# A change to a kernel

A Trainium2 kernel in Tile for eight cores. Each change is traced through the code before it is run; then its result is given, and at the end why.

## The inputs

From the reference program:

~~~python
kernel_name = 'mk_xattn_ffn_d1_seqx_r4_c04711'
~~~

The reference program's inputs, by name, type and shape, before any split over the cores:

~~~text
x: bfloat16 [4, 512, 256]
ctx_1024: bfloat16 [4, 512, 256]
L0_xattn_Wq: bfloat16 [256, 256]
L0_xattn_bq: bfloat16 [256]
L0_xattn_Wk: bfloat16 [256, 256]
L0_xattn_bk: bfloat16 [256]
L0_xattn_Wv: bfloat16 [256, 256]
L0_xattn_bv: bfloat16 [256]
L0_xattn_Wo: bfloat16 [256, 256]
L0_xattn_bo: bfloat16 [256]
L0_ffn_w1: bfloat16 [1024, 256]
L0_ffn_b1: bfloat16 [1024]
L0_ffn_w2: bfloat16 [256, 1024]
L0_ffn_b2: bfloat16 [256]
~~~

## The kernel

This version passes the check below.

~~~python
import numpy as np
import concourse.bass as bass
import concourse.tile as tile
from concourse import mybir
from concourse.libnrt import (
    PhysicalAddress,
    get_dma_mask_from_physical,
    logical_to_physical_core_id,
)
from concourse.kernels.custom_comms.operand import DstId, remote_transfer
BF = mybir.dt.bfloat16
FP16 = mybir.dt.float16
F32 = mybir.dt.float32
ALU = mybir.AluOpType
ACT = mybir.ActivationFunctionType
AX = mybir.AxisListType
ENG = mybir.EngineType
ALL8 = ("core_a", "core_b", "hbm")
L = 512
MAGIC = 1536.0
def input_shard_spec():
    batch = (("core_a", "core_b"), None, None)
    return {
        "x": batch,
        "ctx_1024": batch,
        "L0_xattn_Wq": ("hbm", None),
        "L0_xattn_bq": ("hbm",),
        "L0_xattn_Wk": ("hbm", None),
        "L0_xattn_bk": ("hbm",),
        "L0_xattn_Wv": ("hbm", None),
        "L0_xattn_bv": ("hbm",),
        "L0_ffn_w1": (ALL8, None),
        "L0_ffn_w2": (None, ALL8),
    }
def _tables():
    p = np.arange(128)
    m = np.arange(128)
    fwd = np.zeros((128, 2, 2, 2, 128))
    for tt in range(2):
        t = (2 * p + tt)[:, None]
        for par in range(2):
            ang = 2 * np.pi * (((2 * m + par)[None, :] * t) % L) / L
            fwd[:, tt, par, 0] = np.cos(ang)
            fwd[:, tt, par, 1] = np.sin(ang)
        fwd[:, tt, 0, 1, 0] = (-1.0) ** t[:, 0]
    fwd /= 16.0
    inv = np.zeros((128, 2, 3, 256))
    tau = np.arange(256)[None, :]
    for par in range(2):
        ang = 2 * np.pi * (((2 * m + par)[:, None] * tau) % L) / L
        inv[:, 0, par] = 2 * np.cos(ang)
        inv[:, 1, par] = 2 * np.sin(ang)
    inv[0, 0, 0] = 1.0
    inv[0, 1, 0] = (-1.0) ** tau[0]
    inv[:, :, 2] = -inv[:, :, 1]
    ident = np.eye(128)
    head = (p[:, None] // 16 == np.arange(8)[None, :]).astype(float)
    ind = np.zeros((128, 4, 32))
    ind[:, 0] = np.concatenate([head, head, head, head], 1)
    ind[:, 1] = np.concatenate([head, -head, head, -head], 1)
    ind[:, 2:4] = -ind[:, 0:2]
    dm = np.zeros((128, 16))
    for h in range(8):
        dm[h, h] = dm[8 + h, h] = 0.5
        dm[h, 8 + h] = 0.5
        dm[8 + h, 8 + h] = -0.5
    row = np.zeros((128, 128))
    row[0, 0] = L / 16.0
    f16 = np.float16
    sel = np.zeros((128, 128))
    for h in range(8):
        sel[h, h::8] = 1.0
    e0 = np.zeros((128, 128))
    e0[0] = 1.0
    cst = np.concatenate([ident, np.zeros((128, 128)), ind.reshape(128, 128), dm, row, sel, e0], 1).astype(f16)
    cst[:, 128:256] = (np.eye(128).astype(np.uint16) * 0x3F80).view(f16)
    return fwd.reshape(128, 1024).astype(f16), inv.reshape(128, 1536).astype(f16), cst
def kernel(tc, ins, outs):
    nc = tc.nc
    with (
        tc.sbuf_pool(name="sb", bufs=1) as sb,
        tc.psum_pool(name="psA", bufs=2) as psA,
        tc.psum_pool(name="psB", bufs=3) as psB,
        tc.psum_pool(name="psC", bufs=2) as psC,
        tc.psum_pool(name="psF", bufs=1) as psF,
        tc.manual_schedule(engines={ENG.PE, ENG.DVE, ENG.Activation, ENG.Pool}),
    ):
        _body(tc, nc, ins, outs, sb, psA, psB, psC, psF)
def _body(tc, nc, ins, outs, sb, psA, psB, psC, psF):
    out = outs[0]
    fwd_np, inv_np, cst_np = _tables()
    fwd_d = nc.inline_tensor(fwd_np, name="dft_fwd")
    inv_d = nc.inline_tensor(inv_np, name="dft_inv")
    cst_d = nc.inline_tensor(cst_np, name="consts")
    NC = cst_np.shape[1]
    x_d, ctx_d = ins["x"], ins["ctx_1024"]
    V, S, G, T = nc.vector, nc.scalar, nc.gpsimd, nc.tensor
    def row(ap):
        return ap.unsqueeze(0)
    def t(shape, dt, name):
        return sb.tile(shape, dt, name=name)
    def pa(shape, dt, name):
        return psA.tile(shape, dt, name=name, tag="A")
    def pb(shape, dt, name):
        return psB.tile(shape, dt, name=name, tag="B")
    def pcc(shape, dt, name):
        return psC.tile(shape, dt, name=name, tag="C")
    x_sb = t([128, 4, 256], BF, "x_sb")
    c_sb = t([128, 4, 256], BF, "c_sb")
    fwd = t([128, 2, 2, 2, 128], FP16, "fwd")
    inv = t([128, 2, 3, 256], FP16, "inv")
    cst = t([128, NC], FP16, "cst")
    wkq = t([128, 2, 256], BF, "wkq")
    wv = t([128, 256], BF, "wv")
    wo = t([128, 2, 256], BF, "wo")
    w12 = t([128, 2, 256], BF, "w12")
    bqk = t([128, 3, 128], BF, "bqk")
    b2 = t([128, 256], BF, "b2")
    bo = t([128, 256], BF, "bo")
    b1 = t([128, 1024], BF, "b1")
    xo = t([128, 2, 256], BF, "xo")
    def half(ap, h):
        return ap[0, h * 256 : (h + 1) * 256, :].rearrange("(p t) d -> p (t d)", t=2)
    def hv(tl, h):
        return tl[:, 2 * h : 2 * h + 2, :].rearrange("p t d -> p (t d)")
    dma = nc.sync.dma_start
    dma(hv(x_sb, 0), half(x_d, 0))
    dma(hv(x_sb, 1), half(x_d, 1))
    dma(
        c_sb[:].rearrange("p (h t) d -> p h (t d)", h=2),
        ctx_d[0, :, :].rearrange("(h p t) d -> p h (t d)", h=2, t=2),
    )
    dma(fwd[:].rearrange("p a b c d -> p (a b c d)"), fwd_d[:, :])
    dma(w12[:, 0], ins["L0_ffn_w1"][:, :])
    dma(w12[:, 1].rearrange("p (t f) -> p t f", t=2), ins["L0_ffn_w2"][:, :].rearrange("(t p) f -> p t f", p=128))
    dma(cst[:], cst_d[:, :])
    dma(wkq[:, 0], ins["L0_xattn_Wk"][:, :])
    dma(wkq[:, 1], ins["L0_xattn_Wq"][:, :])
    dma(wv[:], ins["L0_xattn_Wv"][:, :].rearrange("(h k) d -> k h d", k=16))
    dma(wo[:], ins["L0_xattn_Wo"][:, :].rearrange("(t p) c -> p t c", p=128))
    dma(bqk[:, 1, :], row(ins["L0_xattn_bk"][:]).broadcast_to([128, 128]))
    dma(bqk[:, 0, :], row(ins["L0_xattn_bq"][:]).broadcast_to([128, 128]))
    dma(bqk[:, 2, :], row(ins["L0_xattn_bv"][:]).broadcast_to([128, 128]))
    dma(inv[:].rearrange("p a b c -> p (a b c)"), inv_d[:, :])
    pid = nc.sync.partition_id()
    dma(xo[:], x_d[0, bass.ds((pid % 2) * 256, 256), :].rearrange("(t p) d -> p t d", p=128))
    dma(bo[:], row(ins["L0_xattn_bo"][:]).broadcast_to([128, 256]))
    dma(b1[:], row(ins["L0_ffn_b1"][:]).broadcast_to([128, 1024]))
    id16 = cst[:, 0:128]
    ident = cst[:, 128:256].bitcast(BF)
    ind = cst[:, 256:384].rearrange("p (a b) -> p a b", a=4)
    dmask = cst[0:16, 384:400]
    dc0 = cst[:, 400:528]
    sel = cst[0:16, 528:656]
    ones0 = cst[:, 656:784]
    zf = t([128, 512], BF, "zf")
    V.memset(zf[:], 0.0)
    eps = t([128, 1], F32, "eps")
    V.memset(eps[:], 1e-5)
    warm = t([128, 1], F32, "warm")
    S.preload_act_table_set("natural_log_exp_and_others")
    ones_f = t([128, 128], F32, "ones_f")
    G.memset(ones_f[:], 1.0 / (1024 * 256))
    mcol = t([128, 1], BF, "mcol")
    G.memset(mcol[:], -1.0 / 256)
    self_ = t([16, 128], F32, "self")
    mhalf = t([128, 1], F32, "mhalf")
    G.memset(mhalf[:], -0.5)
    half_ = t([128, 1], F32, "half")
    G.memset(half_[:], 0.5)
    pf = psF.tile([128, 512], F32, name="pf")
    def fill(n, cols=512):
        for _ in range(n):
            T.matmul(pf[:, 0:cols], lhsT=zf[:, 0:128], rhs=zf[:, 0:cols], start=True, stop=True)
    absall = t([128, 8, 2], F32, "absall")
    wall = [t([128, 8, 256], BF, f"wall{k}") for k in range(2)]
    oall = t([128, 2, 2, 128], FP16, "oall")
    yall = t([128, 2, 8, 256], BF, "yall")
    cm = tc.collective(
        replica_groups=[list(range(8))],
        shared_outs=[absall[:], wall[0][:], wall[1][:], oall[:], yall[:]],
        sems=12,
    )
    cc = cm.__enter__()
    s_abs, l_own, *rest = cc.sems
    s_w, s_pair, s_y = rest[0:2], rest[2:4], (rest[4:7], rest[7:10])
    groups = (((1, 2, 3), (4, 5), (6, 7)), ((1,), (2, 3, 4, 5), (6, 7)))
    st = t([128, 4, 6], F32, "st")
    mv = t([128, 4, 2], F32, "mv")
    lnv = t([128, 4], F32, "lnv")
    rstd = t([128, 4], F32, "rstd")
    V.bn_stats(st[:, 0, :], x_sb[:, 0, :])
    V.bn_stats(st[:, 1, :], x_sb[:, 1, :])
    V.bn_aggr(mv[:, 0, :], st[:, 0, :])
    V.bn_aggr(mv[:, 1, :], st[:, 1, :])
    V.bn_stats(st[:, 2, :], x_sb[:, 2, :])
    V.bn_stats(st[:, 3, :], x_sb[:, 3, :])
    V.bn_aggr(mv[:, 2, :], st[:, 2, :])
    V.bn_aggr(mv[:, 3, :], st[:, 3, :])
    for hh in range(2):
        r = slice(2 * hh, 2 * hh + 2)
        S.activation(lnv[:, r], mv[:, r, 1], ACT.Ln, bias=eps[:])
        S.activation(rstd[:, r], lnv[:, r], ACT.Exp, scale=-0.5)
    ce = t([128, 2, 256], FP16, "ce")
    cd = t([128, 2, 256], FP16, "cd")
    G.tensor_tensor(ce[:], c_sb[:, 0:2, :], c_sb[:, 2:4, :], ALU.add)
    G.tensor_tensor(cd[:, 1], c_sb[:, 1, :], c_sb[:, 3, :], ALU.subtract)
    G.dma_start(out=b2[:], in_=row(ins["L0_ffn_b2"][:]).broadcast_to([128, 256]))
    xn = t([128, 4, 256], FP16, "xn")
    for i in range(4):
        if i == 2:
            V.tensor_tensor(cd[:, 0], c_sb[:, 0, :], c_sb[:, 2, :], ALU.subtract)
        V.tensor_scalar(xn[:, i, :], x_sb[:, i, :], mv[:, i, 0:1], rstd[:, i : i + 1], ALU.subtract, ALU.mult)
    xe = t([128, 2, 256], FP16, "xe")
    xd = t([128, 2, 256], FP16, "xd")
    V.tensor_tensor(xe[:], xn[:, 0:2, :], xn[:, 2:4, :], ALU.add)
    V.tensor_tensor(xd[:], xn[:, 0:2, :], xn[:, 2:4, :], ALU.subtract)
    part = t([128, 2], F32, "part")
    junk = t([128, 256], BF, "junk")
    S.activation(junk[:], w12[:, 0], ACT.Abs, accum_out=part[:, 0:1])
    S.activation(junk[:], w12[:, 1], ACT.Abs, accum_out=part[:, 1:2])
    inc = cc.remote_dma_broadcast_einops(absall[:], part[:], remote_sem=s_abs, repeat="R p f -> S p R f", local_sem=l_own)
    def dft_part(pp, par, src):
        for dt_ in range(2):
            for tt in range(2):
                T.matmul(
                    pp[dt_][:, :, par, :],
                    lhsT=src[:, tt, dt_ * 128 : (dt_ + 1) * 128],
                    rhs=fwd[:, tt, par, :, :],
                    start=tt == 0,
                    stop=tt == 1,
                )
    wT = t([128, 3, 2, 128], BF, "wT")
    fill(10)
    cfp = [pb([128, 2, 2, 128], F32, f"cf_ps{d}") for d in range(2)]
    xfp = [[p([128, 2, 128], F32, f"xf_ps{cs}{d}") for d, p in enumerate(ps)] for cs, ps in enumerate(((pcc, pcc), (pb, pa)))]
    dft_part(cfp, 0, ce)
    dft_part(cfp, 1, cd)
    ps = pa([128, 3, 2, 128], BF, "ps_wT")
    for k in range(2):
        for d in range(2):
            T.transpose(ps[:, k, d, :], wkq[:, k, d * 128 : (d + 1) * 128], ident)
    def dft_x(par, src):
        for cs in range(2):
            for d in range(2):
                for tt in range(2):
                    T.matmul(
                        xfp[cs][d][:, par, :],
                        lhsT=src[:, tt, d * 128 : (d + 1) * 128],
                        rhs=fwd[:, tt, par, cs, :],
                        start=tt == 0,
                        stop=tt == 1,
                    )
    dft_x(0, xe)
    dft_x(1, xd)
    cf = t([128, 2, 2, 2, 128], FP16, "cf")
    S.copy(cf[:, 0], cfp[0][:])
    S.copy(wT[:, 0:2], ps[:, 0:2])
    V.tensor_copy(cf[:, 1], cfp[1][:])
    cc.wait_inc(s_abs, inc, acquire=[absall[:]])
    xf = t([128, 2, 2, 2, 128], FP16, "xf")
    tot = t([128, 2], F32, "tot")
    V.tensor_reduce(tot[:], absall[:].rearrange("p r k -> p k r"), AX.X, ALU.add)
    for cs in range(2):
        S.copy(xf[:, 0, cs], xfp[cs][0][:])
        V.tensor_copy(xf[:, 1, cs], xfp[cs][1][:])
    def proj(f, k, cs, p):
        for dt_ in range(2):
            T.matmul(
                p[:],
                lhsT=wT[:, k, dt_, :],
                rhs=f[:, dt_, cs],
                start=dt_ == 0,
                stop=dt_ == 1,
            )
            if dt_ == 0 and cs == 0:
                T.matmul(
                    p[:, 0, 0:1],
                    lhsT=bqk[:, 1 - k, :],
                    rhs=dc0[:, 0:1],
                    start=False,
                    stop=False,
                    skip_group_check=True,
                )
    wop = t([128, 2, 256], BF, "wop")
    for j in range(2):
        for ct in range(2):
            G.tensor_copy(
                wop[:, j, ct * 128 : (ct + 1) * 128].rearrange("p (k h) -> p k h", h=8),
                wo[:, j, ct * 128 : (ct + 1) * 128].rearrange("p (h k) -> p k h", k=16),
            )
    K = t([128, 2, 2, 128], FP16, "K")
    KX = t([128, 2, 128], FP16, "KX")
    G.memset(K[:, 1, 0, 0:1], 0.0)
    kf = [pb([128, 2, 128], F32, f"kf{cs}") for cs in range(2)]
    qf = [pcc([128, 2, 128], F32, f"qf{cs}") for cs in range(2)]
    def flat(ap):
        return ap.rearrange("p a b -> p (a b)")
    proj(cf, 0, 0, kf[0])
    proj(cf, 0, 1, kf[1])
    proj(xf, 1, 0, qf[0])
    for d in range(2):
        T.transpose(ps[:, 2, d, :], wv[:, d * 128 : (d + 1) * 128], ident)
    proj(xf, 1, 1, qf[1])
    pm = pa([128, 2], F32, "pm")
    T.matmul(pm[:], lhsT=ones_f[:], rhs=tot[:], start=True, stop=True)
    S.copy(K[:, 0], kf[0][:])
    S.copy(flat(K[:, 1])[:, 1:256], flat(kf[1][:])[:, 1:256])
    S.copy(KX[:, 0, 0:1], kf[1][:, 0, 0:1])
    S.copy(wT[:, 2], ps[:, 2])
    G.tensor_copy(flat(KX[:])[:, 1:256], flat(K[:, 0])[:, 1:256])
    qs = t([128, 2, 128], FP16, "qs")
    P1 = t([128, 2, 2, 128], FP16, "P1")
    P2 = t([128, 2, 2, 128], FP16, "P2")
    V.tensor_tensor(P1[:, 0], qf[0][:], K[:, 0], ALU.mult)
    S.copy(qs[:], qf[0][:])
    mw = t([128, 4], F32, "mw")
    V.tensor_scalar(mw[:, 0:2], pm[:], 1e-5, None, ALU.max)
    V.tensor_tensor(P1[:, 1], qf[1][:], K[:, 1], ALU.mult)
    V.tensor_tensor(P2[:, 1], qf[1][:], KX[:], ALU.mult)
    V.tensor_tensor(P2[:, 0], qs[:], K[:, 1], ALU.mult)
    vf = [pb([128, 2, 128], F32, f"vf{cs}") for cs in range(2)]
    for cs in range(2):
        for par in range(2):
            dc = cs == 0 and par == 0
            for dt_ in range(2):
                T.matmul(
                    vf[cs][:, par, :],
                    lhsT=cf[:, dt_, cs, par, :],
                    rhs=wT[:, 2, dt_, :],
                    start=dt_ == 0,
                    stop=dt_ == 1 and not dc,
                )
            if dc:
                T.matmul(
                    vf[cs][:, par, :],
                    lhsT=dc0,
                    rhs=bqk[:, 2, :].rearrange("p (h k) -> p k h", k=16),
                    start=False,
                    stop=True,
                )
    Vv = t([128, 2, 2, 128], FP16, "Vv")
    VX = t([128, 2, 128], FP16, "VX")
    S.copy(Vv[:, 0], vf[0][:])
    S.copy(flat(Vv[:, 1]), flat(vf[1][:]))
    S.copy(VX[:], vf[0][:])
    S.copy(VX[0:1, 0, :], vf[1][0:1, 0, :])
    S.copy(Vv[0:1, 1, 0, :], zf[0:1, 0:128])
    SC = 256.0 / (L * 16)
    gt = t([128, 2, 256], BF, "gt")
    lt = t([128, 2, 256], BF, "lt")
    qw = t([128, 2, 256], BF, "qw")
    def below(k):
        V.tensor_scalar(lt[:, k], w12[:, k], thr[:, 2 + k : 3 + k], None, ALU.is_lt)
    def above(k):
        V.tensor_scalar(gt[:, k], w12[:, k], thr[:, k : k + 1], None, ALU.is_gt)
    thr = t([128, 4], F32, "thr")
    G.tensor_scalar(thr[:, 0:2], mw[:, 0:2], 0.5, None, ALU.mult)
    G.tensor_scalar(thr[:, 2:4], mw[:, 0:2], -0.5, None, ALU.mult)
    G.tensor_scalar(lt[:, 1], w12[:, 1], thr[:, 3:4], None, ALU.is_lt)
    Psb = t([128, 2, 2, 32], FP16, "Psb")
    pP = [pa([128, 2, 32], F32, f"pP{cs}") for cs in range(2)]
    for cs, P in ((0, P1), (1, P2)):
        for par in range(2):
            for j in range(2) if cs == 0 else (1, 0):
                T.matmul(
                    pP[cs][:, par, :],
                    lhsT=P[:, j, par, :],
                    rhs=ind[:, par + (2 if cs and j == 0 else 0), :],
                    start=j == cs,
                    stop=j == 1 - cs,
                )
    corr = pa([32, 256], F32, "corr")
    order = [(0, 0), (0, 1), (1, 0), (1, 1)]
    V.tensor_scalar(Psb[:, 0], pP[0][:], SC, None, ALU.mult)
    V.tensor_scalar(Psb[:, 1], pP[1][:], SC, None, ALU.mult)
    below(0)
    above(0)
    idQ = t([128, 128], FP16, "idQ")
    V.tensor_scalar(idQ[:], id16, 127.0, None, ALU.mult)
    V.tensor_copy(self_[:], sel)
    G.tensor_tensor(qw[:, 0], gt[:, 0], lt[:, 0], ALU.subtract)
    G.tensor_scalar(gt[:, 1], w12[:, 1], thr[:, 1:2], None, ALU.is_gt)
    G.tensor_tensor(qw[:, 1], gt[:, 1], lt[:, 1], ALU.subtract)
    xb = t([128, 2, 256], F32, "xb")
    xm = t([128, 2], F32, "xm")
    xc0 = t([128, 2, 256], FP16, "xc0")
    for n, (cs, par) in enumerate(order):
        T.matmul(corr[:], lhsT=Psb[:, cs, par, :], rhs=inv[:, cs, par, :], start=n == 0, stop=n == 3)
    v16 = t([32, 16], F32, "v16")
    v8 = t([32, 8], F32, "v8")
    V.max(v16[:, 0:8], corr[:])
    swap = [(i ^ 8) for i in range(32)]
    nown = t([32, 1], F32, "nown")
    V.tensor_scalar(nown[:], v16[:, 0:1], -1.0, None, ALU.mult)
    V.stream_shuffle(v16[:, 8:16], v16[:, 0:8], swap)
    nb = t([32, 1], F32, "nb")
    V.tensor_reduce(nb[:], v16[:], AX.X, ALU.max, negate=True)
    V.max(v8[:], v16[:])
    pwo = pcc([128, 2, 256], BF, "pwo")
    pwm = pcc([128, 2], F32, "pwm")
    for ct in range(2):
        for j in range(2):
            T.transpose(pwo[:, ct, j * 128 : (j + 1) * 128], wop[:, j, ct * 128 : (ct + 1) * 128], ident)
    for ct in range(2):
        for j in range(2):
            T.matmul(pwm[:, ct : ct + 1], lhsT=wop[:, j, ct * 128 : (ct + 1) * 128], rhs=mcol[:], start=j == 0, stop=j == 1)
    fill(1)
    pw = [pb([128, 2, 128], BF, f"pw{k}") for k in range(2)]
    def turn_w(k):
        for d in range(2):
            T.transpose(pw[k][:, d, :], qw[:, k, d * 128 : (d + 1) * 128], ident)
    turn_w(0)
    fill(3)
    Ex = t([16, 256], FP16, "Ex")
    S.activation(Ex[:], corr[0:16, :], ACT.Exp, bias=nown[0:16, :])
    shift = t([16, 1], F32, "shift")
    S.activation(shift[:], v16[0:16, 0:1], ACT.Exp, bias=nb[0:16, :])
    dm = t([16, 16], FP16, "dm")
    S.activation(dm[:], dmask, ACT.Copy, scale=shift[:])
    qwT = t([128, 2, 256], BF, "qwT")
    S.copy(qwT[:, 0], pw[0][:].rearrange("p a b -> p (a b)"))
    inc = cc.remote_dma_broadcast_einops(
        wall[0][:], qwT[:, 0], remote_sem=s_w[0], repeat="R p f -> S p R f", local_sem=l_own
    )
    E6 = t([16, 6], F32, "E6")
    ssum = t([16, 1], F32, "ssum")
    S.activation(E6[:], v8[0:16, 0:6], ACT.Exp, bias=nb[0:16, :], accum_out=ssum[:])
    woT = t([128, 2, 256], BF, "woT")
    S.copy(woT[:], pwo[:])
    W = t([16, 256], FP16, "W")
    V.scalar_tensor_tensor(W[:], corr[0:16, :], v8[0:16, 5:6], Ex[:], ALU.is_ge, ALU.mult)
    def residual(i):
        V.scalar_tensor_tensor(xb[:, i], xo[:, i], 1.0, bo[:], ALU.mult, ALU.add, accum_out=xm[:, i : i + 1])
    residual(0)
    pW = pa([128, 2, 16], F32, "pW")
    for tt in range(2):
        T.matmul(pW[:, tt, :], lhsT=W[:].rearrange("h (p t) -> h t p", t=2)[:, tt, :], rhs=dm[:], start=True, stop=True)
    fill(1)
    WT = t([128, 2, 16], FP16, "WT")
    V.tensor_copy(WT[:], pW[:])
    residual(1)
    V.tensor_scalar(xm[:], xm[:], -1.0 / 256, None, ALU.mult)
    pF = pb([128, 2, 2, 8], F32, "pF")
    for cs in range(2):
        for par in range(2):
            for tt in range(2):
                T.matmul(
                    pF[:, cs, par, :],
                    lhsT=fwd[:, tt, par, cs, :],
                    rhs=WT[:, tt, par * 8 : par * 8 + 8],
                    start=tt == 0,
                    stop=tt == 1,
                )
    turn_w(1)
    S.copy(qwT[:, 1], pw[1][:].rearrange("p a b -> p (a b)"))
    woC = t([128, 2, 256], FP16, "woC")
    wom = t([128, 2], F32, "wom")
    S.copy(wom[:], pwm[:])
    for ct in range(2):
        S.activation(woC[:, ct], pwo[:, ct], ACT.Identity, bias=wom[:, ct : ct + 1])
    for i in range(2):
        S.activation(xc0[:, i], xb[:, i], ACT.Identity, bias=xm[:, i : i + 1])
    prs = pa([128, 1], F32, "prs")
    T.matmul(prs[:], lhsT=self_[:], rhs=ssum[:], start=True, stop=True)
    fill(3)
    Fs = t([128, 2, 2, 8], FP16, "Fs")
    V.tensor_copy(Fs[:], pF[:])
    PA = t([128, 2, 2, 128], FP16, "PA")
    PB = t([128, 2, 2, 128], FP16, "PB")
    RI = t([128, 2, 2, 128], FP16, "RI")
    def hk(ap):
        return ap.rearrange("p a (k h) -> p a k h", h=8)
    def bc(cs):
        return Fs[:, cs].unsqueeze(2).broadcast_to([128, 2, 16, 8])
    V.tensor_tensor(hk(PA[:, 0]), hk(Vv[:, 0]), bc(0), ALU.mult)
    V.tensor_tensor(hk(PB[:, 0]), hk(Vv[:, 1]), bc(1), ALU.mult)
    G.tensor_tensor(hk(PB[:, 1]), hk(VX[:]), bc(1), ALU.mult)
    cc.remote_dma_broadcast_einops(
        wall[1][:], qwT[:, 1], remote_sem=s_w[1], repeat="R p f -> S p R f", local_sem=l_own
    )
    rc = t([128, 1], F32, "rc")
    V.reciprocal(rc[:], prs[:])
    V.tensor_tensor(RI[:, 0], PA[:, 0], PB[:, 0], ALU.subtract)
    V.tensor_tensor(hk(PA[:, 1]), hk(Vv[:, 1]), bc(0), ALU.mult)
    V.tensor_tensor(RI[:, 1], PA[:, 1], PB[:, 1], ALU.add)
    woQ = t([128, 2, 256], FP16, "woQ")
    V.reciprocal(mw[:, 3:4], mw[:, 0:1])
    V.tensor_scalar(woQ[:], woC[:], 127.0, None, ALU.mult)
    V.tensor_scalar(mw[:, 2:3], mw[:, 3:4], ((1.0 + 1e-5) / 256) ** 0.5, None, ALU.mult)
    osb = t([128, 2, 2, 128], FP16, "osb")
    po = [[pool([128, 128], F32, f"po{i}{hf}") for hf, pool in enumerate((pcc, pb))] for i in range(2)]
    for cs in range(2):
        for i in range(2):
            for hf in range(2):
                for par in range(2):
                    T.matmul(
                        po[i][hf][:],
                        lhsT=RI[:, cs, par, :],
                        rhs=inv[:, cs, par + (hf if par else 0), i * 128 : (i + 1) * 128],
                        start=cs + par == 0,
                        stop=cs + par == 2,
                    )
    for i in range(2):
        V.tensor_scalar(osb[:, i, 0], po[i][0][:], rc[:], None, ALU.mult)
        S.activation(osb[:, i, 1], po[i][1][:], ACT.Copy, scale=rc[:])
        for arm in tc.SwitchCoreId([ENG.Pool], n=128):
            me = arm.logical % 8
            node = arm.node_id_4 & 1
            transfers = []
            taken = 0
            for hf in (0, 1):
                pd = logical_to_physical_core_id(arm.logical - me % 2 + hf, node, trn_type="TRN2")
                to = PhysicalAddress.from_phys(pd)
                free = get_dma_mask_from_physical(arm.pa.phys, pd) & ~taken
                eng = [e for e in range(16) if free >> e & 1][:8]
                mask = sum(1 << e for e in eng)
                taken |= mask
                assert len(eng) == 8
                transfers.append(
                    remote_transfer(
                        dst_ids=[DstId(rid=to.rid, pnc=to.pnc)],
                        dma_engine_mask=mask,
                        remote_sem=s_pair[i].sem,
                        src=osb[:, i, hf],
                        dst=oall[:, i, me % 2],
                    )
                )
            cc.remote_dma_fused(transfers, local_sem=l_own)
        cc.wait_inc(s_pair[i], 16, acquire=[oall[:, i]])
    cc.wait_inc(
        l_own,
        3 * G.remote_dma_broadcast_local_sem_inc + 32,
        acquire_for_writing=[part[:], qwT[:], osb[:]],
        block_collective=True,
    )
    for k in range(2):
        cc.wait_inc(s_w[k], inc, acquire=[wall[k][:]])
    S.preload_act_table_set("gelu_and_others")
    xc = [pcc([128, 257], F32, f"xc{i}") for i in range(2)]
    xs = [pb([128, 257], F32, f"xs{i}") for i in range(2)]
    xr = pb([128, 2, 256], F32, "xr")
    VS = ((1.0 + 1e-5) / 256) ** 0.5 / 127
    for i in range(2):
        V.memset(xs[i][:, 256:257], 1e-10)
        V.memset(xc[i][:, 256:257], 1e-5 / VS)
    def head(p, i, eye):
        T.matmul(p[:, 0:256], lhsT=eye, rhs=xc0[:, i, :], start=True, stop=False)
    def heads(p, i, w):
        for s in range(2):
            T.matmul(p[:, 0:256], lhsT=oall[:, i, s, :], rhs=w[:, s, :], start=False, stop=s == 1)
    for i in range(2):
        head(xs[i], i, id16)
        head(xc[i], i, idQ[:])
    for i in range(2):
        heads(xs[i], i, woC)
        heads(xc[i], i, woQ)
    def rows(i, parts):
        for k in parts:
            if k < 2:
                T.matmul(xr[:, i], lhsT=ones0, rhs=(bo, b2)[k][:], start=k == 0, stop=False)
            elif k == 2:
                T.matmul(xr[:, i], lhsT=ident, rhs=xo[:, i, :], start=False, stop=False)
            else:
                T.matmul(xr[:, i], lhsT=oall[:, i, k - 3, :], rhs=woT[:, k - 3, :], start=False, stop=k == 4)
    rows(0, range(5))
    xqT = t([128, 2, 2, 128], BF, "xqT")
    x1b = t([128, 2, 256], F32, "x1b")
    xsq = t([128, 257], BF, "xsq")
    mx = [t([128, 8], F32, f"mx_{i}") for i in range(2)]
    q16 = [t([128, 256], FP16, f"q16_{i}") for i in range(2)]
    dg = t([128, 128], BF, "dg")
    xq = t([128, 256], BF, "xq")
    def var(i):
        S.activation(xsq[:], xc[i][:], ACT.Square, scale=mw[:, 2:3], accum_out=mx[i][:, 1:2])
        G.tensor_tensor(mx[i][:, 3:4], mx[i][:, 1:2], half_[:], ALU.pow)
    def amax(i):
        V.tensor_reduce(mx[i][:, 4:5], xs[i][:], AX.X, ALU.max, apply_absolute_value=True)
    def inv_amax(i):
        V.reciprocal(mx[i][:, 5:6], mx[i][:, 4:5])
    def quant(i):
        V.tensor_scalar(q16[i][:], xc[i][:, 0:256], mx[i][:, 5:6], MAGIC, ALU.mult, ALU.add)
    def bias_scale(i):
        V.tensor_scalar(dg[:], ident, mx[i][:, 3:4], mx[i][:, 5:6], ALU.mult, ALU.mult)
    def inv_rms(i):
        V.reciprocal(mx[i][:, 7:8], mx[i][:, 3:4])
    def deq(i):
        V.tensor_tensor(mx[i][:, 6:7], mx[i][:, 4:5], mx[i][:, 7:8], ALU.mult)
    px = [pa([128, 2, 128], (FP16, BF)[i], f"px_{i}") for i in range(2)]
    def turn(i):
        for d in range(2):
            T.transpose(px[i][:, d, :], (q16[0], xq)[i][:, d * 128 : (d + 1) * 128], (id16, ident)[i])
    var(0)
    amax(0)
    inv_amax(0)
    quant(0)
    turn(0)
    bias_scale(0)
    var(1)
    S.activation(xqT[:, 0], px[0][:], ACT.Copy, bias=-MAGIC)
    S.copy(x1b[:, 0], xr[:, 0])
    inv_rms(0)
    amax(1)
    deq(0)
    inv_amax(1)
    inv_rms(1)
    quant(1)
    deq(1)
    V.tensor_scalar(xq[:], q16[1][:], -MAGIC, mx[1][:, 6:7], ALU.add, ALU.mult)
    ph = {}
    def bias1(i, n):
        ph[i, n] = (pb, pcc)[i]([128, 512], F32, f"ph_{i}{n}")
        T.matmul(ph[i, n][:], lhsT=(dg[:], ones0)[i], rhs=b1[:, n * 512 : (n + 1) * 512], start=True, stop=False)
    bias1(1, 0)
    bias1(0, 0)
    h = t([128, 2, 1026], BF, "h")
    am = t([128, 2, 8], F32, "am")
    sq = t([128, 1024], BF, "sq")
    hq = t([128, 2, 1024], FP16, "hq")
    hT = t([128, 2, 8, 128], BF, "hT")
    pt = {}
    def ffn1(i, n):
        for d in range(2):
            T.matmul(
                ph[i, n][:],
                lhsT=xqT[:, i, d, :],
                rhs=wall[0][:, 4 * n : 4 * n + 4, d * 128 : (d + 1) * 128],
                start=False,
                stop=d == 1,
            )
        S.activation(h[:, i, n * 512 : (n + 1) * 512], ph[i, n][:], ACT.Gelu, scale=1.0 if i else mx[i][:, 6:7])
    V.memset(h[:, :, 1024:1025], 1e-5 * 1e-5**0.5)
    def absmax(i, n):
        src = h[:, i, n * 512 : (n + 1) * 512 + (2 - i) * n]
        dst = am[:, i, n : n + 1] if n or i else h[:, i, 1025:1026]
        V.tensor_reduce(dst, src, AX.X, ALU.max, apply_absolute_value=True)
    def scale(i):
        if i:
            V.tensor_scalar(am[:, i, 3:4], am[:, i, 1:2], am[:, i, 0:1], 1.0 / 127.0, ALU.max, ALU.mult)
            y_scale(0)
        else:
            V.tensor_scalar(am[:, i, 3:4], am[:, i, 1:2], 1.0 / 127.0, None, ALU.mult)
        V.reciprocal(am[:, i, 4:5], am[:, i, 3:4])
        V.tensor_scalar(hq[:, i], h[:, i, 0:1024], am[:, i, 4:5], MAGIC, ALU.mult, ALU.add)
    pieces = (((0, 3), (3, 6), (6, 8)), ((0, 2), (2, 4), (4, 8)))
    def transposes(i):
        pt[i] = [p([128, b - a, 128], FP16, f"pt_{i}{a}") for (a, b), p in zip(pieces[i], (pa, pa, pcc))]
        for (a, b), p in zip(pieces[i], pt[i]):
            for f in range(a, b):
                T.transpose(p[:, f - a, :], hq[:, i, f * 128 : (f + 1) * 128], id16)
    def integers(i, k):
        a, b = pieces[i][k]
        S.activation(hT[:, i, a:b], pt[i][k][:], ACT.Copy, bias=-MAGIC)
    def ffn2(i, pools):
        py = [p([128, 256 // len(pools)], F32, f"py_{i}{c}") for c, p in enumerate(pools)]
        for fs in [range(*k) for k in pieces[i]]:
            for c, p in enumerate(py):
                n = 256 // len(pools)
                for f in fs:
                    T.matmul(
                        p[:],
                        lhsT=hT[:, i, f, :],
                        rhs=wall[1][:, f, c * n : (c + 1) * n],
                        start=f == 0,
                        stop=f == 7,
                    )
        return py
    def rms_a(i):
        S.activation(sq[:], h[:, i, 0:1024], ACT.Square, accum_out=am[:, i, 5:6])
    def rms_b(i):
        G.tensor_scalar(am[:, i, 5:6], am[:, i, 5:6], 1.0 / 1024.0, 1e-5, ALU.mult, ALU.add)
        G.tensor_tensor(am[:, i, 6:7], am[:, i, 5:6], mhalf[:], ALU.pow)
    def y_scale(i):
        V.scalar_tensor_tensor(am[:, i, 7:8], am[:, i, 6:7], am[:, i, 3:4], mw[:, 1:2], ALU.mult, ALU.mult)
    def result(i, py, c):
        n = py[c].shape[-1]
        k = slice(c * n, (c + 1) * n)
        V.scalar_tensor_tensor(yall[:, i, 0, k], py[c][:], am[:, i, 7:8], x1b[:, i, k], ALU.mult, ALU.add)
    ov = out[:, :, :].rearrange("b (s i p) d -> p i (b s) d", s=2, i=2)
    def send(i, c, pieces):
        k = slice(c * 256 // pieces, (c + 1) * 256 // pieces)
        for arm in tc.SwitchCoreId([ENG.Pool], n=256):
            me = arm.logical % 8
            node = arm.node_id_4 & 1
            phys = [logical_to_physical_core_id(arm.logical - me + r, node, trn_type="TRN2") for r in range(8)]
            to = PhysicalAddress.from_phys(phys[0])
            masks = [get_dma_mask_from_physical(q, phys[0]) for q in phys]
            for sem, g in zip(s_y[i], groups[i]):
                if me in g:
                    cc.remote_dma_fused(
                        [
                            remote_transfer(
                                dst_ids=[DstId(rid=to.rid, pnc=to.pnc)],
                                dma_engine_mask=masks[me],
                                remote_sem=sem.sem,
                                src=yall[:, i, 0, k],
                                dst=yall[:, i, me, k],
                            )
                        ],
                        local_sem=l_own,
                    )
                    if i and c:
                        n = (1 + pieces) * bin(masks[me]).count("1")
                        cc.wait_inc(l_own, n, acquire_for_writing=[yall[:, :, 0]], block_collective=True)
                if not me and c == pieces - 1:
                    n = pieces * sum(bin(masks[r]).count("1") for r in g)
                    cc.wait_inc(sem, n, acquire=[yall[:, i, g[0] : g[-1] + 1]])
    def store():
        for arm in tc.SwitchCoreId([ENG.SP], n=256):
            if arm.logical % 8:
                continue
            for i in range(2):
                for g in groups[i]:
                    r = slice(0 if g[0] == 1 else g[0], g[-1] + 1)
                    nc.sync.dma_start(ov[:, i, r], yall[:, i, r])
    ffn1(0, 0)
    bias1(0, 1)
    ffn1(0, 1)
    turn(1)
    absmax(0, 0)
    V.tensor_copy(xqT[:, 1], px[1][:])
    rms_a(0)
    rows(1, range(5))
    bias1(1, 1)
    ffn1(1, 0)
    ffn1(1, 1)
    absmax(0, 1)
    scale(0)
    rms_b(0)
    transposes(0)
    for k in range(3):
        integers(0, k)
    absmax(1, 0)
    absmax(1, 1)
    scale(1)
    py0 = ffn2(0, (pcc,))
    transposes(1)
    rms_a(1)
    integers(1, 0)
    integers(1, 1)
    S.copy(x1b[:, 1], xr[:, 1])
    result(0, py0, 0)
    V.tensor_scalar(hT[:, 1, 4:8], pt[1][2][:], -MAGIC, None, ALU.add)
    rms_b(1)
    send(0, 0, 1)
    py1 = ffn2(1, (pcc, pa))
    y_scale(1)
    V.tensor_copy(am[:, 1, 2:3], x1b[:, 1, 255:256])
    for c in range(2):
        result(1, py1, c)
        send(1, c, 2)
    store()
    cm.__exit__(None, None, None)
~~~

## The check

Each version is built for the chip and then run in the instruction-level simulator with its race detector on. The run must end, and the outputs must be finite and agree with the reference within bounds. A version can fail by a data race, a semaphore race, a deadlock, NaN or inf, wrong values, a read of memory that it has not written, or a refusal by the build. The simulator fills memory that was never written with NaN and refuses most reads of bytes that still belong to an earlier tile. Tile gives a tile its slot at its first write; tiles of one tag take their slots in the order in which the code first writes them, while other ready work may be reordered; a deadlock over slots is found when the kernel is built.

## Change 1, to the kernel above

~~~diff
--- before.py
+++ after.py
@@ -183,8 +183,8 @@
     )
     cc = cm.__enter__()
     s_abs, l_own, *rest = cc.sems
-    s_w, s_pair, s_y = rest[0:2], rest[2:4], (rest[4:7], rest[7:10])
-    groups = (((1, 2, 3), (4, 5), (6, 7)), ((1,), (2, 3, 4, 5), (6, 7)))
+    s_w, s_pair, s_y = rest[0:2], rest[2:4], (rest[4:6], rest[6:10])
+    groups = (((1, 2, 3), (4, 5, 6, 7)), ((1,), (4, 5), (2, 3), (6, 7)))
     st = t([128, 4, 6], F32, "st")
     mv = t([128, 4, 2], F32, "mv")
     lnv = t([128, 4], F32, "lnv")
~~~

### Trace

1. Hunk 1, first line: `s_y` becomes `(rest[4:6], rest[6:10])`, so half `i=0` has two semaphores and half `i=1` has four. Second line: `groups` becomes `((1,2,3),(4,5,6,7))` for `i=0` and `((1,),(4,5),(2,3),(6,7))` for `i=1`. Places reached: the `zip(s_y[i], groups[i])` loop in `send`, its `acquire` slices of `yall`, and the slices in `store`. No tile, PSUM tag or shape changes.

2. Semaphore supply. `sems=12` and `s_abs, l_own, *rest = cc.sems` leave ten in `rest`, indices 0 to 9. `s_w` takes 0,1; `s_pair` takes 2,3; `s_y[0]` takes 4,5; `s_y[1]` takes 6,7,8,9. That is 2+2+2+4 = 10, none shared. Does any slice fall short and make `zip` drop a group? `i=0`: two semaphores, two groups. `i=1`: four and four. No group is lost.

3. Is each sender in exactly one group per half? `i=0`: 1,2,3 in the first, 4,5,6,7 in the second. `i=1`: 1; 4,5; 2,3; 6,7. Each of 1 to 7 occurs once, and 0 never. So each of cores 1 to 7 issues one transfer per `send`, three in all: `send(0,0,1)`, `send(1,0,2)`, `send(1,1,2)`.

4. Sender's local wait: `n = (1 + pieces) * bin(masks[me]).count("1")` with pieces 2 gives three times the mask count, matching three transfers. It sits inside `if me in g`, entered once in `send(1,1,2)`, so it is emitted once per sender as the trip count demands. It does not depend on group length.

5. Core 0's waits, `i=0`, pieces 1, c 0: the condition `c == pieces - 1` holds at once. First trip waits on `rest[4]` for the mask counts of 1,2,3 and acquires `yall[:, 0, 1:4]`; second waits on `rest[5]` for 4,5,6,7 and acquires `yall[:, 0, 4:8]`. Senders 4 to 7 name the same `sem.sem` through the same zip, so increments and wait agree. An intermediate count cannot satisfy the wait, since it asks for the full sum of all contributors. With a mask of at most 16 engines the sum is at most 64. The Trainium skill's DMA page warns that only the full count means landed data; here the full count is what is awaited.

6. `i=1`, pieces 2: at c=0 only transfers are issued; at c=1 core 0 waits for twice the counts. Trips: `rest[6]` for core 1, slots 1:2; `rest[7]` for 4,5, slots 4:6; `rest[8]` for 2,3, slots 2:4; `rest[9]` for 6,7, slots 6:8. Both column halves of a sender count on the same semaphore, and the wait needs both. Could the half-sum of one core plus extra from another pass early? No: each contributor gives at most its own share, and the total equals the whole sum.

7. Does the non-ascending order 4,5 before 2,3 matter? Waits are on distinct semaphores, so an early arrival simply stays counted. Core 0's Pool waits in sequence, and no other core waits for core 0 at this stage: arms 1 to 7 wait only on their own `l_own`. No cycle arises.

8. Slices: `g[0] : g[-1]+1` needs contiguous ascending members within a group. (4,5,6,7), (4,5), (2,3), (6,7) and (1,2,3) all are. Acquired slots are 1 to 7 in each half, with no overlap.

9. `store`: `slice(0 if g[0] == 1 else g[0], g[-1] + 1)`. `i=0`: 0:4, 4:8. `i=1`: 0:2, 4:6, 2:4, 6:8. Each covers 0 to 7 once, so every output row is written once and no two stores overlap in DRAM. Slot 0 is written by `result` on VectorE, in both halves of columns, before the store is traced. Slots 1 to 7 have each been acquired in step 5 or 6 through a slice containing them. Six stores result.

10. Legality of a four-slot store: `ov[:, i, 4:8]` is 128 by 4 by 256 against `yall[:, 0, 4:8]` of equal shape; partitions stay in dim 0. Merging `(b s)` has steps 512·256 and 256·256, a ratio of 2 with s=2, independent of the slice. It closes.

11. Forecast: the riskiest new access is the store of `yall[:, 1, 2:4]` and `4:6`, now under separate semaphores; the acquires on `rest[8]` and `rest[7]` with twice both senders' mask counts close it. No fault is left standing, so a pass is expected.

Verdict before the run: it passes the check (chance of passing: 95 in 100).

### Result

The version passed the check.

## Why change 1 passed

A near version failed with a semaphore race:

~~~text
concourse.bass_interp.WorkerRaceCondition: Worker process crashed during simulation: 7 (exit code 1), 8 (exit code 1)
Worker 7 raised bass_rust.SemaphoreRace: Pool (I-6253) clears semaphore 102:collective_1_88 from 136 to 0 but is not ordered after these increments of it, which may then land after it:
Pool (I-889) (incremented it to 88)
(The other workers' errors are in this exception's `raised`, and on stderr.)
~~~

From that version to this one:

~~~diff
--- before.py
+++ after.py
@@ -184,5 +184,5 @@
     cc = cm.__enter__()
     s_abs, l_own, *rest = cc.sems
-    s_w, s_pair, s_y = rest[0:2], rest[2:4], (rest[4:7], rest[7:10])
+    s_w, s_pair, s_y = rest[0:2], rest[2:4], (rest[4:6], rest[6:10])
     groups = (((1, 2, 3), (4, 5, 6, 7)), ((1,), (4, 5), (2, 3), (6, 7)))
     st = t([128, 4, 6], F32, "st")
~~~

The easiest place to break is the pairing in `zip(s_y[i], groups[i])`: Python's `zip` silently drops what has no partner. The line `s_y = ... (rest[4:6], rest[6:10])` gives two semaphores for two groups at i=0 and four for four at i=1, so every core 1 to 7 is in exactly one pair per half.

The near version keeps the same `groups` with `(rest[4:7], rest[7:10])`. At i=1 it has three semaphores for four groups, so `(6, 7)` is dropped. Cores 6 and 7 still make the i=0 transfer with `local_sem=l_own`, but never reach the nested `if i and c` line `cc.wait_inc(l_own, n, ..., block_collective=True)`. On the other senders that call runs as a Pool wait, because it has `block_collective=True`. Cores 6 and 7 announce nothing there, and when arms announce different totals, the join after them raises the count on the smaller arms up to the largest. A wait after the join can therefore be met without the i=0 transfer's own increment, so nothing orders that increment before the semaphore's clear.

The message fits: exactly two workers fail, 7 and 8, which are cores 6 and 7 if workers are counted from 1, and a Pool clear is not ordered after an increment. The message names the semaphore only as `102:collective_1_88`, but in the code `l_own` is the only one that cores 6 and 7 raise on their own cores with no wait of their own for it afterwards. The step from 88 to 136 is 48, which fits the join's padding to three times a mask of 16 engines. Core 0 would also lack the acquire of slots 6:8 at i=1 (no run shows this consequence). The rule comes from the code, and the ordering demand from the message.

On a chip. No chip run of this version is shown, and a pass in the simulator leaves that open.

The trace in hindsight. The forecast was right. Step 2 decided it: ten semaphores split 2+2+2+4, with two and four matching the group counts. Step 4 saw that the sender's `l_own` wait sits inside `if me in g`, which is the line the near version's cores 6 and 7 lose.

Step 7 is false in "Core 0's Pool waits in sequence": the `s_y` calls have no `block_collective=True`, so they execute nothing and hold no engine; later accesses to the acquired `yall` slices, here the SP stores, wait for the counts. The absence of a cycle stands. The result settles the doubts over group order and the slices of the six stores.

To carry over. When a change regroups senders paired with semaphores through `zip`, count both sequences for each half, and check which local waits inside the loop disappear with a dropped pair.
